# Causal attention and local-window transformer layers with a gated MLP

A Trainium2 kernel in raw Bass, and a series of changes to it. Each change is traced through the code, then its result is given.

`build` follows `PLAN`: a causal attention stage and a stack of six local-attention layers, each done twice, with the residual kept in `res`. Inside a layer the 16 tiles are software-pipelined. Every compute engine walks `TURNS` and calls `tile(i + k, stage)` with its own offsets, so the stages of several tiles are under way at once. The tensor engine forms scores in PSUM. Vector subtracts the row maxima into `pe_`, Scalar takes the exponential in place, Vector sums the rows and writes the reciprocals `rl`, and GpSimd multiplies the two into `pn`, which the tensor engine then transposes. The single buffers `pe_`, `rl` and `pn` are guarded only by semaphores; `done(name, n)` stands for the count `n0 + n + START` with `n0 = L * TILES`.

## The inputs

The reference program's inputs, by name, type and shape:

~~~text
L0_attn_a_x: float32 [2, 1024, 128]
L0_attn_a_Wq: float32 [3, 128, 128]
L0_attn_a_bq: float32 [3, 128]
L0_attn_a_Wk: float32 [3, 128, 128]
L0_attn_a_bk: float32 [3, 128]
L0_attn_a_Wv: float32 [3, 128, 128]
L0_attn_a_bv: float32 [3, 128]
L0_attn_a_Wo: float32 [3, 128, 128]
L0_attn_a_bo: float32 [3, 128]
L0_attn_a_ln_g: float32 [3, 128]
L0_attn_a_ln_b: float32 [3, 128]
L0_attn_a_Wout: float32 [128, 384]
L0_attn_a_bout: float32 [128]
L0_attn_a_ln2_g: float32 [128]
L0_attn_a_ln2_b: float32 [128]
L0_attn_b_Wqkv: float32 [128, 384]
L0_attn_b_Wout: float32 [128, 128]
L0_ffn_Wqkv: float32 [6, 128, 3072]
L0_ffn_q_scale: float32 [6, 64]
L0_ffn_k_scale: float32 [6, 64]
L0_ffn_Wo: float32 [6, 1024, 128]
L0_ffn_ln_g: float32 [6, 128]
L0_ffn_ln_b: float32 [6, 128]
L0_ffn_W1: float32 [6, 128, 682]
L0_ffn_b1: float32 [6, 682]
L0_ffn_W2: float32 [6, 341, 128]
L0_ffn_b2: float32 [6, 128]
~~~

## The kernel

This version passes the check below. Parts that the changes do not touch are left out, as marked.

~~~python
from contextlib import ExitStack
import numpy as np
import concourse.bass as bass
from concourse import mybir
F32 = mybir.dt.float32
BF16 = mybir.dt.bfloat16
ALU = mybir.AluOpType
ACT = mybir.ActivationFunctionType
AX = mybir.AxisListType
P = 128
BATCH, SEQ = 2, 1024
TOK = BATCH * SEQ
HEADS, HD = 16, 8
QT = SEQ // P
QUADS = HEADS // 4
SCALES = 3
DEPTH = 6
TILES = BATCH * QT
LH, LD = 16, 64
INNER = LH * LD
WIN = 32
HID = 341
HCH = [(0, 128), (128, 128), (256, 85)]
XW_COLS = WIN + 1 + SEQ
LN_EPS = 1e-5
CH = 512
NEG = -1e30
START = 1
COMBO_Q = [0, 0, 0, 1, 1, 2]
COMBO_K = [0, 1, 2, 0, 1, 0]
MROW = 8 * len(COMBO_Q)
AROW = MROW + 3
CROWS = 9
STEPS = [(c, kt, max(CH * c, P * kt), CH * (c + 1) - max(CH * c, P * kt))
         for c in range(2) for kt in range(4 * c + 4)]
NSTEP = len(STEPS)
# ... lines 37 to 55 left out
ORDER = quad_order()
PLAN = (("causal", "a"), ("layers", 0), ("causal", "b"), ("layers", 1))
def build(nc, t, out, scratch):
    with ExitStack() as ctx:
        def sb(name, shape, dt=F32, stack=ctx):
            return stack.enter_context(nc.sbuf_tensor(name, shape, dt))
        names = {}
        def sem(name):
            if name not in names:
                names[name] = ctx.enter_context(nc.semaphore(name))
            return names[name]
        ps = ctx.enter_context(nc.psum_tensor("ps", [P, 8, CH], F32))
# ... lines 68 to 80 left out
        PLACE = (step, 6, 2, lnc[:], lnq[:])
        wide = ps[:, 6:8, :].rearrange("p x n -> p (x n)")
        def pair(bank):
            return ps[:, bank:bank + 2, :].rearrange("p x n -> p (x n)")
# ... lines 85 to 102 left out
        def ln_square(act, k, place):
            chain, bank, v, centred, squares = place
            act.wait_ge(chain, k + 2)
            nc.scalar.activation(squares, centred, ACT.Square).then_inc(chain, 1)
        def ln_deviation(act, k, place):
            chain, bank, v, centred, squares = place
            act.wait_ge(chain, k + 4)
            nc.scalar.activation(dev8[:, v - 2, :], ps[:, v, 0:QT], ACT.Sqrt, bias=eps_col[:, 0:1]).then_inc(chain, 1)
        def ln_centre(dve, k, src, place):
            chain, bank, v, centred, squares = place
            dve.wait_ge(chain, k + 1)
            nc.vector.tensor_tensor(centred, src, pair(bank), ALU.subtract).then_inc(chain, 1)
        def ln_factors(dve, k, place):
# ... lines 116 to 119 left out
            nc.vector.tensor_tensor(squares.rearrange("p (x n) -> p x n", n=P), ident[:].unsqueeze(1).to_broadcast([P, QT, P]),
                                    rdev8[:, v - 2, :].unsqueeze(2).to_broadcast([P, QT, P]), ALU.mult).then_inc(chain, 1)
        def ln_scale(dve, k, dst, place, gain=None, shift=None):
            chain, bank, v, centred, squares = place
            dve.wait_ge(chain, k + 8)
            if gain is None:
                nc.vector.tensor_tensor(dst, centred, pair(bank), ALU.mult).then_inc(chain, 2)
            else:
                nc.vector.tensor_tensor(centred, centred, pair(bank), ALU.mult).then_inc(chain, 1)
                dve.wait_ge(chain, k + 9)
                nc.vector.tensor_scalar(dst, centred, gain, shift, ALU.mult, ALU.add).then_inc(chain, 1)
        def ln_pe(pe, k, src):
            ln_mean(pe, k, src, PLACE)
            ln_variance(pe, k, PLACE)
            ln_spread(pe, k, PLACE)
        def ln_act(act, k):
            ln_square(act, k, PLACE)
            ln_deviation(act, k, PLACE)
        def ln_dve(dve, k, src, dst, gain, shift):
            ln_centre(dve, k, src, PLACE)
            ln_factors(dve, k, PLACE)
            ln_scale(dve, k, dst, PLACE, gain, shift)
        LN = 10
# ... lines 143 to 159 left out
            def _(act):
                for k, place in both:
                    ln_square(act, k, place)
                for k, place in both:
                    ln_deviation(act, k, place)
# ... lines 165 to 183 left out
            def _(sp):
                sp.dma_start(res[:], t["x"]).then_inc(const_in, 16)
                sp.dma_start(ident[:], t["ident"]).then_inc(const_in, 16)
                sp.dma_start(identb[:], t["identb"]).then_inc(const_in, 16)
                sp.wait_ge(const_in, 48)
            @block.gpsimd
            def _(pool):
                nc.gpsimd.memset(mean_w[:], 1.0 / P)
                nc.gpsimd.memset(ones_w[:], 1.0)
                nc.gpsimd.memset(eps_col[:], LN_EPS)
        def causal(kind):
            with ExitStack() as local:
                def lb(name, shape, dt=F32):
                    return sb(f"{kind}_{name}", shape, dt, local)
# ... lines 198 to 236 left out
                with nc.Block() as block:
# ... lines 238 to 248 left out
                    def _(pool):
                        nc.gpsimd.memset(vq[:, :, :, :], 0.0).then_inc(vq_ready, 1)
                        pool.wait_ge(vq_ready, 1)
                        nc.gpsimd.memset(vq[:, :, :, HD:HD + 1], 1.0)
# ... lines 253 to 258 left out
                    def _(dve):
                        nc.vector.memset(nm[:], 0.0).then_inc(s1_free, 3)
                    @block.scalar
                    def _(act):
                        nc.scalar.activation(lnc[:, 0:1], eps_col[:], ACT.Copy).then_inc(s2_free, 2)
                    @block.tensor
                    def _(pe):
                        nc.tensor.matmul(ps[:, 0, 0:P], ident_b(), ident_b(), start=True, stop=True).then_inc(pt_free, 1)
                loaded, stacked, parted = [0], [0], [0, 0]
                def load(sp, dst, src):
                    loaded[0] += 16
                    sp.dma_start(dst, src).then_inc(w_in, 16)
# ... lines 271 to 289 left out
                def stack(sp, dst, src):
                    stacked[0] += 16
                    sp.dma_start(dst, src).then_inc(stack_in, 16)
                zeroed = sem(k + "zeroed")
                with nc.Block() as block:
                    @block.gpsimd
                    def _(pool):
                        for i in range(2):
                            nc.gpsimd.memset(qs[i][:, :, :].bitcast(F32), 0.0).then_inc(zeroed, 1)
                            nc.gpsimd.memset(ks[i][:, :, :].bitcast(F32), 0.0).then_inc(zeroed, 1)
                    @block.sync
                    def _(sp):
# ... lines 302 to 309 left out
                def between(i, prepares):
# ... lines 311 to 326 left out
                    with nc.Block() as block:
# ... lines 328 to 395 left out
                            def part(a, n):
                                act.wait_ge(chains["qk"[a]], z["qk"[a]] + 2 + 2 * n)
                                nc.scalar.activation(parts[:, a, n, :], (rest if n else qkf)[a], ACT.Copy).then_inc(chains["qk"[a]], 1)
# ... lines 399 to 412 left out
                        def _(dve):
# ... lines 414 to 423 left out
                            if before:
# ... lines 425 to 430 left out
                                nc.vector.tensor_tensor(onm[:, :, :].rearrange("p x (h d) -> p x h d", d=HD), turned[:, :, :, 0:HD],
                                                        rden[:, :, :].unsqueeze(3).to_broadcast([P, QT, HEADS, HD]), ALU.mult).then_inc(step, 1)
                            if now or after:
                                dve.wait_ge(w_in, loaded[0])
                            def scale(a):
                                dve.wait_ge(chains["qk"[a]], z["qk"[a]] + 1)
                                nc.vector.tensor_scalar(qkf[a].rearrange("p (c n) -> p c n", c=2), ps[:, 2 * a:2 * a + 2, :],
                                                        bqk[:, w_after, a:a + 1], qscale if a == 0 else 1.0,
                                                        ALU.add, ALU.mult).then_inc(chains["qk"[a]], 1)
                            def subtract(a, n):
                                dve.wait_ge(chains["qk"[a]], z["qk"[a]] + 3 + 2 * n)
                                nc.vector.tensor_tensor(parts[:, a, 2, :] if n else rest[a], (rest if n else qkf)[a],
                                                        parts[:, a, n, :], ALU.subtract).then_inc(chains["qk"[a]], 1)
# ... lines 444 to 448 left out
                            if now:
                                dve.wait_ge(chains["v"], z["v"] + 1)
                                nc.vector.tensor_tensor(vrow[:, :, :], ps[:, 4:6, :].rearrange("p a (t n) -> p (a t) n", n=P),
                                                        bvb[:].unsqueeze(1).to_broadcast([P, QT, P]), ALU.add).then_inc(chains["v"], 1)
                            if after:
                                subtract(0, 1)
# ... lines 455 to 484 left out
                        def _(sp):
                            load_ahead(sp, i)
# ... lines 487 to 592 left out
        def ident_b():
            return identb[:]
        def layers(call):
            with ExitStack() as local:
                def lb(name, shape, dt=F32):
                    return sb(f"l{call}_{name}", shape, dt, local)
# ... lines 599 to 618 left out
                rn = lb("rn", [P, 2, LH])
                qt_ = lb("qt", [P, 2, LH // 2, P])
                kt_ = lb("kt", [P, LH // 2, WIN + SEQ])
                mx = lb("mx", [P, LH])
                pe_ = lb("pe", [P, LH, 2 * WIN])
                pn = lb("pn", [P, LH, 2 * WIN])
                rl = lb("rl", [P, LH])
                lsum = lb("lsum", [P, LH])
                ptl = lb("ptl", [P, LH // 2, P])
                xw = lb("xw", [P, 4, P])
                yb = lb("yb", [P, LH, CH])
                dev = lb("dev", [P, BATCH, QT])
                rdev = lb("rdev", [P, BATCH, QT])
# ... lines 632 to 636 left out
                def load_attn(sp, L):
                    sp.dma_start(wqk[:], t["lWqkv"][bass.ds(L, 1), :, 0:2 * INNER]).then_inc(a_in, 16)
                    sp.dma_start(wvt[:, :, :], t["lWvT"][bass.ds(L, 1)]).then_inc(a_in, 16)
                    sp.dma_start(wo[:, :, :], t["lWo"][bass.ds(L, 1)].rearrange("a (g p) o -> p (a g) o", p=P)).then_inc(a_in, 16)
                    sp.dma_start(sc[:, 0, :], t["q_scale"][bass.ds(L, 1), :].to_broadcast([P, LD])).then_inc(a_in, 16)
                    sp.dma_start(sc[:, 1, :], t["k_scale"][bass.ds(L, 1), :].to_broadcast([P, LD])).then_inc(a_in, 16)
                A_IN = 80
                def load_mlp(sp, L):
# ... lines 645 to 652 left out
                M_IN = 12 * 16
                with nc.Block() as block:
                    @block.sync
                    def _(sp):
                        sp.dma_start(base[:, :, :, :], t["rot"]).then_inc(lin, 16)
                        sp.dma_start(lmask[:, :, :], t["lmask"]).then_inc(lin, 16)
                        load_attn(sp, 0)
                    @block.vector
                    def _(dve):
                        nc.vector.memset(xa[:, :, :], 0.0)
                        nc.vector.memset(xb[:, :, :], 0.0)
                        nc.vector.memset(kt_[:, :, 0:WIN], 0.0)
                M = {n: sem(c + n) for n in (
                    "mean_ready", "centred", "squared", "var_ready", "dev_done", "rdev_done", "diag_done", "spread_ready", "scaled",
                    "xn_done", "gate_ready", "a_ready", "gelu_done", "h_done", "w2_ready", "out_done")}
                S = {n: sem(c + n) for n in (
                    *(what + of for what in "qk" for of in ("_ready", "_squared", "_summed", "_read", "_rotated", "_unit", "_turned", "_placed")),
                    "sd_done", "rmax_done", "rn_done", "s_ready", "mx_done", "s_read", "exp_done", "sum_done", "rl_done", "p_done",
                    "p_turned", "p_placed", "xw_ready", "xw_done", "y_ready", "y_read_a", "y_read_v", "g_ready", "g_read", "mh_ready", "mh_read", "tables_done")}
                def scale_tables(pool):
                    for a in range(2):
                        full = sc[:, a, :].unsqueeze(1).to_broadcast([P, QT, LD])
                        nc.gpsimd.tensor_tensor(tab[:, 2 * a, :, :], base[:, 2 * a, :, :], full, ALU.mult).then_inc(S["tables_done"], 1)
                        for lo, hi in ((0, 32), (32, 0)):
                            part = sc[:, a, hi:hi + 32].unsqueeze(1).to_broadcast([P, QT, 32])
                            nc.gpsimd.tensor_tensor(tab[:, 2 * a + 1, :, lo:lo + 32], base[:, 2 * a + 1, :, lo:lo + 32], part, ALU.mult).then_inc(S["tables_done"], 1)
                with nc.Block() as block:
                    stream_norm(block, (rc[:, 0, :], rc[:, 1, :]),
                                [(xa[0:64, u, WIN:WIN + SEQ], xa[64:P, u, WIN + 1:WIN + 1 + SEQ]) for u in range(BATCH)])
                    @block.gpsimd
                    def _(pool):
                        pool.wait_ge(lin, 32)
                        pool.wait_ge(a_in, A_IN)
                        scale_tables(pool)
                    @block.sync
                    def _(sp):
                        pass
                with nc.Block() as block:
                    @block.gpsimd
                    def _(pool):
                        for one in (*S.values(), *M.values()):
                            pool.sem_inc(one, START)
                def project_qk(pe, done, t, a):
                    pe.wait_ge(*(done("q_read", t + 1) if a else done("k_read", t)))
                    for x in range(2):
                        last = nc.tensor.matmul(ps[:, x, :], xa[:, t // QT, WIN + t % QT * P:WIN + (t % QT + 1) * P],
                                                wqk[:, a * INNER + x * CH:a * INNER + (x + 1) * CH], start=True, stop=True)
                    last.then_inc(S["qk"[a] + "_ready"], 1)
                def square_qk(act, done, t, a):
                    act.wait_ge(*done("qk"[a] + "_ready", t + 1))
                    act.wait_ge(*done("qk"[a] + "_summed", t))
                    nc.scalar.activation(sq[:, a, :].rearrange("p (x n) -> p x n", x=2), ps[:, 0:2, :], ACT.Square).then_inc(S["qk"[a] + "_squared"], 1)
                def deviations(act, done, t):
                    act.wait_ge(*done("q_summed", t + 1))
                    act.wait_ge(*done("k_summed", t + 1))
                    nc.scalar.activation(ss[:, :, :], ss[:, :, :], ACT.Sqrt).then_inc(S["sd_done"], 1)
                def rotate_qk(dve, done, t, a):
# ... lines 710 to 715 left out
                    dsin = rs[:, a, :].rearrange("p (h d) -> p h d", d=LD)
                    nc.vector.tensor_tensor(dst, src, tab[:, 2 * a, t % QT, :].unsqueeze(1).to_broadcast([P, LH, LD]), ALU.mult)
                    for lo, hi in ((0, 32), (32, 0)):
                        ins = nc.vector.tensor_tensor(dsin[:, :, lo:lo + 32], src[:, :, hi:hi + 32],
                                                      tab[:, 2 * a + 1, t % QT, lo:lo + 32].unsqueeze(1).to_broadcast([P, LH, 32]), ALU.mult)
                    ins.then_inc(S["qk"[a] + "_read"], 1)
                def sum_qk(dve, done, t, a):
                    dve.wait_ge(*done("qk"[a] + "_squared", t + 1))
                    nc.vector.tensor_reduce(ss[:, a, :], sq[:, a, :].rearrange("p (h d) -> p h d", d=LD), AX.X, ALU.add).then_inc(S["qk"[a] + "_summed"], 1)
# ... lines 725 to 731 left out
                def add_rotated(pool, done, t, a):
                    pool.wait_ge(*done("qk"[a] + "_read", t + 1))
                    nc.gpsimd.tensor_tensor(turns[t % 2][a], turns[t % 2][a], rs[:, a, :], ALU.add).then_inc(S["qk"[a] + "_rotated"], 1)
                def scale_to_unit(pool, done, t, a):
                    pool.wait_ge(*done("qk"[a] + "_rotated", t + 1))
                    pool.wait_ge(*done("rn_done", t + 1))
                    pool.wait_ge(*done("qk"[a] + "_turned", t))
                    nc.gpsimd.tensor_tensor(qkn[:, a, :].rearrange("p (h d) -> p h d", d=LD),
                                            turns[t % 2][a].rearrange("p (h d) -> p h d", d=LD),
                                            rn[:, a, :].unsqueeze(2).to_broadcast([P, LH, LD]), ALU.mult).then_inc(S["qk"[a] + "_unit"], 1)
                def signals(n0):
                    def done(name, n, per_tile=1):
                        return S[name], per_tile * n0 + n + START
                    return done
                with nc.Block() as block:
                    then = signals(0)
                    @block.tensor
                    def _(pe):
                        for a in range(2):
                            project_qk(pe, then, 0, a)
                    @block.scalar
                    def _(act):
                        for a in range(2):
                            square_qk(act, then, 0, a)
                        deviations(act, then, 0)
                    @block.vector
                    def _(dve):
                        for a in range(2):
                            rotate_qk(dve, then, 0, a)
                            sum_qk(dve, then, 0, a)
                        reciprocal_norms(dve, then, 0)
                    @block.gpsimd
                    def _(pool):
                        for stage in (add_rotated, scale_to_unit):
                            for a in range(2):
                                stage(pool, then, 0, a)
                with nc.Fori(0, DEPTH) as L:
                    def count(name, per_layer, n):
                        return M[name], L * per_layer + n + START
                    ln_place = ((rs[:, 0, :], rs[:, 1, :], 0), (lnc[:], lnq[:], 2))
                    def mean(pe, u):
                        if u:
                            pe.wait_ge(*count("scaled", BATCH, u))
                        for cc in range(2):
                            last = nc.tensor.matmul(ps[:, cc, :], mean_w[:], xb[:, u, WIN + cc * CH:WIN + (cc + 1) * CH], start=True, stop=True)
                        last.then_inc(M["mean_ready"], 1)
                    def centre(dve, u):
                        dve.wait_ge(*count("mean_ready", BATCH, u + 1))
                        nc.vector.tensor_tensor(ln_place[u][0], xb[:, u, WIN:WIN + SEQ], pair(0), ALU.subtract).then_inc(M["centred"], 1)
                    def squares_ln(act, u):
                        act.wait_ge(*count("centred", BATCH, u + 1))
                        nc.scalar.activation(ln_place[u][1], ln_place[u][0], ACT.Square).then_inc(M["squared"], 1)
                    def variance(pe, u):
                        pe.wait_ge(*count("squared", BATCH, u + 1))
                        for x in range(QT):
                            last = nc.tensor.matmul(ps[:, ln_place[u][2], x:x + 1], ln_place[u][1][:, x * P:(x + 1) * P], mean_w[:, 0:1], start=True, stop=True)
                        last.then_inc(M["var_ready"], 1)
                    def deviation(act, u):
                        act.wait_ge(*count("var_ready", BATCH, u + 1))
                        nc.scalar.activation(dev[:, u, :], ps[:, ln_place[u][2], 0:QT], ACT.Sqrt, bias=eps_col[:, 0:1]).then_inc(M["dev_done"], 1)
                    def factors(dve, u):
                        dve.wait_ge(*count("dev_done", BATCH, u + 1))
                        nc.vector.reciprocal(rdev[:, u, :], dev[:, u, :]).then_inc(M["rdev_done"], 1)
                        dve.wait_ge(*count("rdev_done", BATCH, u + 1))
                        nc.vector.tensor_tensor(ln_place[u][1].rearrange("p (x n) -> p x n", n=P), ident[:].unsqueeze(1).to_broadcast([P, QT, P]),
                                                rdev[:, u, :].unsqueeze(2).to_broadcast([P, QT, P]), ALU.mult).then_inc(M["diag_done"], 1)
                    def spread(pe, u):
                        pe.wait_ge(*count("diag_done", BATCH, u + 1))
# ... lines 800 to 802 left out
                    def normalise_ln(dve, u):
                        dve.wait_ge(m_in, M_IN * (L + 1))
                        dve.wait_ge(*count("spread_ready", BATCH, u + 1))
                        nc.vector.tensor_tensor(ln_place[u][0], ln_place[u][0], pair(0), ALU.mult).then_inc(M["scaled"], 1)
                        dve.wait_ge(*count("scaled", BATCH, u + 1))
                        nc.vector.tensor_scalar(ln_place[u][0], ln_place[u][0], gcols[:, 0:1], gcols[:, 1:2], ALU.mult, ALU.add).then_inc(M["xn_done"], 1)
                    with nc.Block() as block:
                        n0 = L * TILES
                        done = signals(n0)
                        def tile(t, stage, *args):
                            if 0 <= t < TILES:
                                stage(t, *args)
                        TURNS = range(-4, TILES + 1)
                        @block.sync
                        def _(sp):
                            load_mlp(sp, L)
                        @block.tensor
                        def _(pe):
                            shared = []
                            def product(t, a):
                                if t:
                                    project_qk(pe, done, t, a)
# ... lines 825 to 832 left out
                            def transpose_qk(t, a):
                                pe.wait_ge(*done("qk"[a] + "_unit", t + 1))
                                transposes("qk"[a], t, qkn[:, a, :])
                            def transpose_p(t):
                                pe.wait_ge(*done("p_done", t + 1))
                                transposes("p", t, pn[:, :, :].rearrange("p h j -> p (h j)"))
                            def score(t, part):
                                if part == 0:
# ... lines 841 to 844 left out
                                    for x in range(2):
                                        nc.tensor.matmul(ps[:, 4 + x, :], identb[:],
                                                         lmask[:, t % QT, :].unsqueeze(1).to_broadcast([P, 8, 2 * WIN]),
                                                         start=True, stop=False, skip_group_check=True)
                                for h in range(8 * part, 8 * part + 8):
# ... lines 850 to 878 left out
                            def project(t):
# ... lines 880 to 883 left out
                                pe.wait_ge(*done(*shared[-1]))
                                for h in range(LH):
                                    last = nc.tensor.matmul(ps[:, 2, :], mh[:, h, :], yb[:, h, :], start=h == 0, stop=h == LH - 1)
                                last.then_inc(S["g_ready"], 1)
                                shared.append(("g_read", t + 1))
                            def ln_mean(t):
                                if t == TILES - 1:
                                    pe.wait_ge(*done("k_read", TILES))
                                    mean(pe, 0)
                            def ln_variance(t):
                                if t == TILES - 1:
                                    variance(pe, 0)
                            def ln_spread(t):
                                if t == TILES - 1:
                                    spread(pe, 0)
                            def head_weights():
                                for h in range(LH):
                                    e = 64 * (h % 2)
                                    last = nc.tensor.matmul(ps[:, 4 + h // 8 * 2 + h % 2, h % 8 // 2 * P:(h % 8 // 2 + 1) * P],
# ... lines 903 to 923 left out
                        def _(act):
                            def squares(t, a):
                                if t:
                                    square_qk(act, done, t, a)
                            def norms(t):
                                if t:
                                    deviations(act, done, t)
                            def place_q(t):
                                act.wait_ge(*done("q_turned", t + 1))
                                act.wait_ge(*done("s_ready", max(t - 1, 0)))
                                nc.scalar.activation(qt_[:, t % 2, :, :].rearrange("p (x g) n -> p x (g n)", x=2), ps[:, 2:4, :], ACT.Copy).then_inc(S["q_placed"], 1)
                            def place_k(t):
# ... lines 936 to 938 left out
                                for x in range(2):
                                    ins = nc.scalar.activation(kt_[:, 4 * x:4 * x + 4, WIN + t % QT * P:WIN + (t % QT + 1) * P],
                                                               ps[:, 2 + x, :].rearrange("p (g n) -> p g n", n=P), ACT.Copy)
                                ins.then_inc(S["k_placed"], 1)
                            def place_p(t):
                                act.wait_ge(*done("p_turned", t + 1))
                                act.wait_ge(*done("y_ready", 2 * t, 2))
                                nc.scalar.activation(ptl[:, :, :].rearrange("p (x g) n -> p x (g n)", x=2), ps[:, 2:4, :], ACT.Copy).then_inc(S["p_placed"], 1)
# ... lines 947 to 953 left out
                            def exponentials(t):
                                act.wait_ge(*done("s_read", t + 1))
                                nc.scalar.activation(pe_[:, :, :], pe_[:, :, :], ACT.Exp, scale=8.0).then_inc(S["exp_done"], 1)
                            def take_mixed(t, half):
                                act.wait_ge(*done("y_ready", 2 * t + half + 1, 2))
                                act.wait_ge(S["g_ready"], L * (TILES // 4) + t // 4 + START)
                                o = (t % 4) * P + half * 64
                                for w in range(2):
                                    ins = nc.scalar.activation(
                                        yb[:, :, o + 32 * w:o + 32 * w + 32].rearrange("p (g e) n -> p e g n", e=2)[:, 0],
                                        ps[:, 6, w * 256:(w + 1) * 256].rearrange("p (g n) -> p g n", n=WIN), ACT.Copy)
                                ins.then_inc(S["y_read_a"], 1)
                            def ln_square(t):
                                if t == TILES - 1:
                                    squares_ln(act, 0)
                            def ln_deviation(t):
                                if t == TILES - 1:
                                    deviation(act, 0)
                            def take_head_weights():
                                act.wait_ge(S["mh_ready"], L + 1 + START)
                                for g in range(2):
                                    ins = nc.scalar.activation(mh[:, 8 * g:8 * g + 8, :].rearrange("p (r e) n -> p e r n", e=2),
                                                               ps[:, 4 + 2 * g:6 + 2 * g, :].rearrange("p e (r n) -> p e r n", n=P), ACT.Copy)
                                ins.then_inc(S["mh_read"], 1)
                            for i in TURNS:
                                if i == -2:
                                    take_head_weights()
                                tile(i, place_p)
                                tile(i + 3, squares, 1)
                                tile(i + 2, place_q)
                                tile(i + 1, ln_square)
                                tile(i + 1, exponentials)
                                tile(i, take_mixed, 0)
                                tile(i + 2, place_k)
                                tile(i + 4, squares, 0)
                                tile(i + 1, ln_deviation)
                                tile(i, take_mixed, 1)
                                tile(i + 3, norms)
                                tile(i + 1, place_windows)
                        @block.gpsimd
                        def _(pool):
                            def add(t, a):
                                if t:
                                    add_rotated(pool, done, t, a)
                            def unit(t, a):
                                if t:
                                    scale_to_unit(pool, done, t, a)
                            def normalise(t):
                                pool.wait_ge(*done("rl_done", t + 1))
                                pool.wait_ge(*done("p_turned", t))
                                nc.gpsimd.tensor_tensor(pn[:, :, :], pe_[:, :, :], rl[:].unsqueeze(2).to_broadcast([P, LH, 2 * WIN]), ALU.mult).then_inc(S["p_done"], 1)
                            for i in TURNS:
                                tile(i + 1, unit, 0)
                                tile(i + 1, unit, 1)
                                tile(i, normalise)
                                tile(i + 2, add, 0)
                                tile(i + 2, add, 1)
                        @block.vector
                        def _(dve):
                            def rotate(t, a):
                                if t:
                                    rotate_qk(dve, done, t, a)
                            def sum_squares(t, a):
                                if t:
                                    sum_qk(dve, done, t, a)
                            def norms(t):
                                if t:
                                    reciprocal_norms(dve, done, t)
                            def subtract_maxima(t):
                                dve.wait_ge(*done("s_ready", t + 1))
                                sc_ps = ps[:, 4:6, :].rearrange("p e (g j) -> p e g j", j=2 * WIN)
                                mxv = mx[:].rearrange("p (e g) -> p e g", e=2)
                                nc.vector.tensor_reduce(mxv, sc_ps, AX.X, ALU.max).then_inc(S["mx_done"], 1)
                                dve.wait_ge(*done("mx_done", t + 1))
                                dve.wait_ge(*done("p_done", t))
                                nc.vector.tensor_tensor(pe_[:, :, :].rearrange("p (g e) j -> p e g j", e=2), sc_ps,
                                                        mxv.unsqueeze(3).to_broadcast([P, 2, LH // 2, 2 * WIN]), ALU.subtract).then_inc(S["s_read"], 1)
                            def sums(t):
                                dve.wait_ge(*done("exp_done", t + 1))
                                nc.vector.tensor_reduce(lsum[:], pe_[:, :, :], AX.X, ALU.add).then_inc(S["sum_done"], 1)
                                dve.wait_ge(*done("sum_done", t + 1))
                                dve.wait_ge(*done("p_done", t))
                                nc.vector.reciprocal(rl[:], lsum[:]).then_inc(S["rl_done"], 1)
                            def take_mixed(t, half):
                                dve.wait_ge(*done("y_ready", 2 * t + half + 1, 2))
                                dve.wait_ge(S["g_ready"], L * (TILES // 4) + t // 4 + START)
                                o = (t % 4) * P + half * 64
                                for w in range(2):
                                    ins = nc.vector.tensor_copy(
                                        yb[:, :, o + 32 * w:o + 32 * w + 32].rearrange("p (g e) n -> p e g n", e=2)[:, 1],
                                        ps[:, 7, w * 256:(w + 1) * 256].rearrange("p (g n) -> p g n", n=WIN))
                                ins.then_inc(S["y_read_v"], 1)
                            def take_projected(t):
                                if t % 4 != 3:
                                    return
                                dve.wait_ge(S["g_ready"], L * (TILES // 4) + t // 4 + 1 + START)
                                o = WIN + (t % QT // 4) * CH
                                nc.vector.tensor_tensor(xb[0:64, t // QT, o:o + CH], ps[0:64, 2, :], xa[0:64, t // QT, o:o + CH], ALU.add)
                                nc.vector.tensor_tensor(xb[64:P, t // QT, o + 1:o + 1 + CH], ps[64:P, 2, :], xa[64:P, t // QT, o + 1:o + 1 + CH], ALU.add).then_inc(S["g_read"], 4)
                            def ln_centre(t):
                                if t == TILES - 1:
                                    dve.wait_ge(*done("q_rotated", TILES))
                                    dve.wait_ge(*done("k_rotated", TILES))
                                    centre(dve, 0)
                            def ln_factors(t):
                                if t == TILES - 1:
                                    factors(dve, 0)
                            def ln_scale(t):
                                if t == TILES - 1:
                                    normalise_ln(dve, 0)
                            for i in TURNS:
                                tile(i, take_mixed, 0)
                                tile(i + 1, sums)
                                tile(i + 3, sum_squares, 1)
                                tile(i + 2, ln_centre)
                                tile(i + 1, ln_factors)
                                tile(i + 4, rotate, 0)
                                tile(i + 3, norms)
                                tile(i, take_mixed, 1)
                                tile(i, ln_scale)
                                tile(i + 4, sum_squares, 0)
                                tile(i + 2, subtract_maxima)
                                tile(i, take_projected)
                                tile(i + 4, rotate, 1)
                    with nc.Block() as block:
                        then = signals((L + 1) * TILES)
                        def ahead(pool):
                            for stage in (add_rotated, scale_to_unit):
                                for a in range(2):
                                    stage(pool, then, 0, a)
                        @block.sync
                        def _(sp):
                            load_attn(sp, L + 1)
                        @block.gpsimd
                        def _(pool):
                            pool.wait_ge(a_in, A_IN * (L + 2))
                            scale_tables(pool)
                            ahead(pool)
                        @block.tensor
                        def _(pe):
                            def hidden(c, g):
                                n = 3 * c + g
                                h0, w = HCH[g]
                                if g == 0:
                                    pe.wait_ge(*count("xn_done", BATCH, c // 2 + 1))
                                if n >= 2:
                                    pe.wait_ge(*count("h_done", 12, n - 1))
                                for half in (1, 0):
                                    last = nc.tensor.matmul(ps[0:w, 3 + 2 * (n % 2) + half, :], w1[:, half * HID + h0:half * HID + h0 + w],
                                                            ln_place[c // 2][0][:, (c % 2) * CH:(c % 2 + 1) * CH], start=True, stop=True)
                                    last.then_inc(M["gate_ready" if half else "a_ready"], 1)
                            def output(c):
                                pe.wait_ge(*count("h_done", 12, 3 * c + 3))
                                if c:
                                    pe.wait_ge(*count("out_done", 4, c))
                                for g, (h0, w) in enumerate(HCH):
                                    last = nc.tensor.matmul(ps[:, 7, :], w2[0:w, g, :], hh[0:w, c % 2, g, :], start=g == 0, stop=g == 2)
                                last.then_inc(M["w2_ready"], 1)
                            pe.wait_ge(m_in, M_IN * (L + 1))
                            mean(pe, 1)
                            for g in range(3):
# ... lines 1115 to 1137 left out
                            def gate(c, g):
                                w = HCH[g][1]
                                act.wait_ge(*count("gate_ready", 12, 3 * c + g + 1))
                                nc.scalar.activation(gl[0:w, c % 2, g, :], ps[0:w, 4 + 2 * ((3 * c + g) % 2), :], ACT.Gelu, bias=b1[0:w, 1, g:g + 1]).then_inc(M["gelu_done"], 1)
# ... lines 1142 to 1157 left out
                        def _(dve):
                            def products(c, first, end):
                                for g in range(first, end):
                                    n, w = 3 * c + g, HCH[g][1]
                                    dve.wait_ge(*count("gelu_done", 12, n + 1))
                                    dve.wait_ge(*count("a_ready", 12, n + 1))
                                    nc.vector.scalar_tensor_tensor(hh[0:w, c % 2, g, :], ps[0:w, 3 + 2 * (n % 2), :], b1[0:w, 0, g:g + 1], gl[0:w, c % 2, g, :], ALU.add, ALU.mult).then_inc(M["h_done"], 1)
                            def stream(c):
                                u, o = c // 2, WIN + (c % 2) * CH
                                dve.wait_ge(*count("w2_ready", 4, c + 1))
                                nc.vector.scalar_tensor_tensor(xa[0:64, u, o:o + CH], ps[0:64, 7, :], gcols[0:64, 2:3], xb[0:64, u, o:o + CH], ALU.add, ALU.add)
# ... lines 1169 to 1189 left out
                with nc.Block() as block:
                    @block.sync
                    def _(sp):
                        sp.wait_ge(a_in, A_IN * (DEPTH + 1))
                    @block.vector
                    def _(dve):
                        r = res[:, :].rearrange("p (b n) -> p b n", b=BATCH)
                        nc.vector.tensor_tensor(r[0:64], r[0:64], xa[0:64, :, WIN:WIN + SEQ], ALU.add)
                        nc.vector.tensor_tensor(r[64:P], r[64:P], xa[64:P, :, WIN + 1:WIN + 1 + SEQ], ALU.add)
        for stage, which in PLAN:
            (causal if stage == "causal" else layers)(which)
        with nc.Block() as block:
            @block.sync
            def _(sp):
                sp.dma_start(out, res[:]).then_inc(out_done, 16)
                sp.wait_ge(out_done, 16)
def constants():
    f = np.float32
    def bf(a):
        u = np.asarray(a, f).view(np.uint32)
        return ((u + 0x7FFF + ((u >> 16) & 1)) >> 16).astype(np.uint16)
# ... lines 1211 to 1237 left out
    base_scale = (half + f(0.4 * LD)) / f(1.4 * LD)
    power = (np.arange(SEQ, dtype=f) - SEQ // 2) / f(WIN // 2)
    scale = base_scale[None, :] ** power[:, None]
    scale = np.concatenate([scale, scale], -1)
# ... lines 1242 to 1244 left out
    rot = np.ascontiguousarray(rot.reshape(4, QT, P, LD).transpose(2, 0, 1, 3))
    i = n % WIN
    j = np.arange(2 * WIN)
    ok = (j[None, :] >= i[:, None]) & (j[None, :] <= i[:, None] + WIN)
    lmask = np.repeat(np.where(ok, 0.0, NEG)[:, None, :], QT, 1)
    lmask[:WIN, 0, :WIN] = NEG
    return {"ident": np.eye(P, dtype=f), "identb": bf(np.eye(P)), "mask_q": mask_q,
            "mask_k": np.ascontiguousarray(mask_q.T), "rot": rot, "lmask": bf(lmask),
            "zero_row": np.zeros((1, P), f), **crow}
BF16_CONSTANTS = ("identb", "mask_q", "mask_k", "lmask", "crow_qa", "crow_ka", "crow_qb", "crow_kb")
def arrays(inputs):
    g = {k.replace("L0_", ""): np.asarray(v) for k, v in inputs.items()}
    def tr(a):
        return np.ascontiguousarray(np.swapaxes(a, -1, -2))
    def wrap(a):
        return np.concatenate([a, a[:1]])
    wv = g["ffn_Wqkv"][:, :, 2 * INNER:]
    wvt = np.ascontiguousarray(wv.reshape(DEPTH, P, LH // 2, P).transpose(0, 3, 2, 1))
    d = {"x": tr(g["attn_a_x"].reshape(TOK, P)),
         "WqT": tr(g["attn_a_Wq"]), "WkT": tr(g["attn_a_Wk"]), "WvT": tr(g["attn_a_Wv"]), "WoT": tr(g["attn_a_Wo"]),
# ... lines 1265 to 1273 left out
def kernel(**inputs):
# ... lines 1275 to 1278 left out
    t = {k[3:]: nc.dram_tensor(k, v.shape, mybir.dt.from_np(v.dtype), kind="ExternalInput").ap() for k, v in data.items()}
    out = nc.dram_tensor("out", (P, TOK), F32, kind="ExternalOutput").ap()
    scratch = nc.dram_tensor("scratch", (2, 2, 3, P, SEQ), BF16, kind="Internal").ap()
# ... lines 1282 to 1287 left out
~~~

## The check

Each version is built for the chip and then run in the instruction-level simulator with its race detector on. The run must end, and the outputs must be finite and agree with the reference within bounds. A version can fail by a data race (a PSUM bank conflict among them), a semaphore race, a deadlock, NaN or inf, wrong values, a read of memory that it has not written, or a refusal by the build. The simulator fills memory that was never written with NaN and refuses most reads of bytes that still belong to an earlier tile.

## Change 1, to the kernel above

~~~diff
--- before.py
+++ after.py
@@ -998,14 +998,9 @@
                             def unit(t, a):
                                 if t:
                                     scale_to_unit(pool, done, t, a)
-                            def normalise(t):
-                                pool.wait_ge(*done("rl_done", t + 1))
-                                pool.wait_ge(*done("p_turned", t))
-                                nc.gpsimd.tensor_tensor(pn[:, :, :], pe_[:, :, :], rl[:].unsqueeze(2).to_broadcast([P, LH, 2 * WIN]), ALU.mult).then_inc(S["p_done"], 1)
                             for i in TURNS:
                                 tile(i + 1, unit, 0)
                                 tile(i + 1, unit, 1)
-                                tile(i, normalise)
                                 tile(i + 2, add, 0)
                                 tile(i + 2, add, 1)
                         @block.vector
@@ -1025,15 +1020,17 @@
                                 mxv = mx[:].rearrange("p (e g) -> p e g", e=2)
                                 nc.vector.tensor_reduce(mxv, sc_ps, AX.X, ALU.max).then_inc(S["mx_done"], 1)
                                 dve.wait_ge(*done("mx_done", t + 1))
-                                dve.wait_ge(*done("p_done", t))
                                 nc.vector.tensor_tensor(pe_[:, :, :].rearrange("p (g e) j -> p e g j", e=2), sc_ps,
                                                         mxv.unsqueeze(3).to_broadcast([P, 2, LH // 2, 2 * WIN]), ALU.subtract).then_inc(S["s_read"], 1)
                             def sums(t):
                                 dve.wait_ge(*done("exp_done", t + 1))
                                 nc.vector.tensor_reduce(lsum[:], pe_[:, :, :], AX.X, ALU.add).then_inc(S["sum_done"], 1)
                                 dve.wait_ge(*done("sum_done", t + 1))
-                                dve.wait_ge(*done("p_done", t))
                                 nc.vector.reciprocal(rl[:], lsum[:]).then_inc(S["rl_done"], 1)
+                            def normalise(t):
+                                dve.wait_ge(*done("rl_done", t + 1))
+                                dve.wait_ge(*done("p_turned", t))
+                                nc.vector.tensor_tensor(pn[:, :, :], pe_[:, :, :], rl[:].unsqueeze(2).to_broadcast([P, LH, 2 * WIN]), ALU.mult).then_inc(S["p_done"], 1)
                             def take_mixed(t, half):
                                 dve.wait_ge(*done("y_ready", 2 * t + half + 1, 2))
                                 dve.wait_ge(S["g_ready"], L * (TILES // 4) + t // 4 + START)
@@ -1066,6 +1063,7 @@
                                 tile(i + 1, sums)
                                 tile(i + 3, sum_squares, 1)
                                 tile(i + 2, ln_centre)
+                                tile(i + 1, normalise)
                                 tile(i + 1, ln_factors)
                                 tile(i + 4, rotate, 0)
                                 tile(i + 3, norms)
~~~

The normalisation of `pe_` by `rl` into `pn` moves from the GpSimd queue to the Vector queue, between `ln_centre` and `ln_factors`, and the `p_done` waits in `subtract_maxima` and `sums` are dropped. Two things are to be checked: whether the `p_turned` wait at the new position can always be met without later Vector work, and whether each `normalise` reads `pe_` and `rl` before they are rewritten.

`normalise(t)` runs in Vector turn t - 1, behind `sums(t)`, and waits for `p_turned` at t, the transposition of tile t - 1. `sums(t)` has already waited for `exp_done` at t + 1. On the Scalar queue, turn t - 1 opens with `tile(i, place_p)`, whose `p_turned` wait for tile t - 1 is that same count t, and `tile(i + 1, exponentials)` follows it. The Trainium skill's page "PSUM — Partial Sum Buffer" calls these queues strict FIFO, so `exp_done` for tile t comes only after `p_turned` has reached t. The wait is met on arrival. The `p_done` behind that transposition was raised in Vector turn t - 2.

`pe_` is next written by `subtract_maxima(t + 1)`, later in turn t - 1. Its write waits for `mx_done` from a reduction queued behind `normalise(t)`, and `exponentials(t + 1)` waits for `s_read` after that. `rl` is next written in `sums(t + 1)`, turn t, behind a `sum_done` wait on a reduction that is also queued later. Both reads precede the rewrites.

Verdict: it passes the check.

Result: the version passed the check.

## Change 2, on top of change 1

~~~diff
--- before.py
+++ after.py
@@ -998,6 +998,10 @@
                             def unit(t, a):
                                 if t:
                                     scale_to_unit(pool, done, t, a)
+                            def normalise(t):
+                                pool.wait_ge(*done("rl_done", t + 1))
+                                pool.wait_ge(*done("p_turned", t))
+                                nc.gpsimd.tensor_tensor(pn[:, :, :], pe_[:, :, :], rl[:].unsqueeze(2).to_broadcast([P, LH, 2 * WIN]), ALU.mult).then_inc(S["p_done"], 1)
                             for i in TURNS:
                                 tile(i + 1, unit, 0)
                                 tile(i + 1, unit, 1)
@@ -1020,6 +1024,7 @@
                                 mxv = mx[:].rearrange("p (e g) -> p e g", e=2)
                                 nc.vector.tensor_reduce(mxv, sc_ps, AX.X, ALU.max).then_inc(S["mx_done"], 1)
                                 dve.wait_ge(*done("mx_done", t + 1))
+                                dve.wait_ge(*done("p_done", t))
                                 nc.vector.tensor_tensor(pe_[:, :, :].rearrange("p (g e) j -> p e g j", e=2), sc_ps,
                                                         mxv.unsqueeze(3).to_broadcast([P, 2, LH // 2, 2 * WIN]), ALU.subtract).then_inc(S["s_read"], 1)
                             def sums(t):
~~~

A GpSimd `normalise` is defined but not called, and `subtract_maxima` again waits on `p_done` before writing `pe_`, while the Vector `normalise` stays in use. Two things are to be checked: whether the `p_done` count awaited by `subtract_maxima(t)` is reached by a `normalise` placed earlier in the Vector queue, and whether `p_done` still rises exactly once per tile.

`subtract_maxima(t)` runs in Vector turn t - 2 and waits for `p_done` at t, which means tiles 0 to t - 1. `tile(i + 1, normalise)` issues `normalise(t - 1)` in that same turn, ahead of `tile(i + 2, subtract_maxima)`. Its own waits look only backwards. `rl_done` at t comes from `sums(t - 1)`, earlier in the turn. `p_turned` at t - 1 was awaited by `place_p(t - 2)` on Scalar before `exponentials(t - 1)`, whose `exp_done` `sums(t - 1)` has consumed. Tile 0 asks for 16L + 1, the `START` increment plus the earlier layers' tiles. So the awaited count is raised by work already in front on the queue.

The GpSimd loop lists only two `unit` and two `add` calls, and a function that is defined but not called emits no instruction. On Vector, `TURNS` is -4 to 16 and `tile` admits i = -1 to 14: 16 calls, each adding 1. A layer therefore adds `TILES` = 16, which agrees with `n0 = L * TILES`, and `transpose_p(t)` at t + 1 follows exactly tile t.

Verdict: it passes the check.

Result: the version passed the check.

## Change 3, on top of change 2

~~~diff
--- before.py
+++ after.py
@@ -1005,6 +1005,7 @@
                             for i in TURNS:
                                 tile(i + 1, unit, 0)
                                 tile(i + 1, unit, 1)
+                                tile(i, normalise)
                                 tile(i + 2, add, 0)
                                 tile(i + 2, add, 1)
                         @block.vector
@@ -1024,7 +1025,6 @@
                                 mxv = mx[:].rearrange("p (e g) -> p e g", e=2)
                                 nc.vector.tensor_reduce(mxv, sc_ps, AX.X, ALU.max).then_inc(S["mx_done"], 1)
                                 dve.wait_ge(*done("mx_done", t + 1))
-                                dve.wait_ge(*done("p_done", t))
                                 nc.vector.tensor_tensor(pe_[:, :, :].rearrange("p (g e) j -> p e g j", e=2), sc_ps,
                                                         mxv.unsqueeze(3).to_broadcast([P, 2, LH // 2, 2 * WIN]), ALU.subtract).then_inc(S["s_read"], 1)
                             def sums(t):
~~~

The GpSimd loop now calls its `normalise` while the Vector loop keeps its own call, and the `p_done` wait in `subtract_maxima` is removed. Two things are to be checked: whether each value of `p_done` that `transpose_p` awaits still stands for one finished tile, and whether the accesses to `pn`, `pe_` and `rl` by the two engines are ordered against each other.

`transpose_p(t)` waits for `p_done` at t + 1, so with `START` = 1 the first layer's tiles 0 and 1 ask for 2 and 3. Both `normalise` functions carry `.then_inc(S["p_done"], 1)` and both loops now call theirs for all 16 tiles. Tile 0 alone lifts the count from 1 to 3, which admits `transpose_p(1)` with no tile 1 in `pn`. The count no longer stands for a tile.

Each `normalise(0)` writes all of `pn[:, :, :]` after the same two waits. `p_turned` at 0 is met by `START`, and `rl_done` at 1 is raised by `sums(0)`. GpSimd's write can begin only after that reciprocal. On Vector, only `sum_squares(2, 1)` stands between `sums(0)` and `normalise(0)`, since `ln_centre` acts only on the last tile, and it waits for `k_squared` from Scalar. Nothing there waits for GpSimd's `normalise(0)`, so two engines write `pn` unordered. This is met before the miscount: one `rl_done` releases both writes, while a transposition needs a completed one. The result is a data race on `pn`.

Verdict: it fails with a data race.

Result: the version failed with a data race.

~~~text
RaceCondition: Single-core race (core 0)
WRITE(l0_pn) without proper synchronization with prior op WRITE(l0_pn) which is Pool instruction #53, but this WRITE is only synchronized with Pool instructions through #51.
Prior Instruction I-13825 :  PL TensorTensor wait:S[l0p_turned]>=R[Pool_tmp_13822] out=[dt.float32@l0_pn_set:[[1024, 128], [1, 1024]]] in=[dt.float32@l0_pe_set:[[1024, 128], [1, 1024]], dt.float32@l0_rl_set:[[16, 128], [1, 16], [0, 64]]] op=AluOpType.mult  update:S[l0p_done]++1
Current Instruction I-14125 : DVE TensorTensor wait:S[l0p_turned]>=R[DVE_tmp_14122] out=[dt.float32@l0_pn_set:[[1024, 128], [1, 1024]]] in=[dt.float32@l0_pe_set:[[1024, 128], [1, 1024]], dt.float32@l0_rl_set:[[16, 128], [1, 16], [0, 64]]] op=AluOpType.mult  update:S[l0p_done]++1
~~~
